# A change to a kernel

A Trainium2 kernel in raw Bass. Each change is traced through the code before it is run; then its result is given, and at the end why.

## The inputs

From the reference program:

~~~python
kernel_name = 'mk_decoder_preln_d2_seqx_r4_00a3cb'
~~~

The reference program's inputs, by name, type and shape:

~~~text
x: float32 [4, 512, 256]
ctx_1024: float32 [4, 1024, 256]
L0_attn_Wq: float32 [256, 256]
L0_attn_bq: float32 [256]
L0_attn_Wk: float32 [256, 256]
L0_attn_bk: float32 [256]
L0_attn_Wv: float32 [256, 256]
L0_attn_bv: float32 [256]
L0_xattn_gamma_media: float32 [256]
L0_xattn_beta_media: float32 [256]
L0_xattn_gamma_lat: float32 [256]
L0_xattn_beta_lat: float32 [256]
L0_xattn_Wq: float32 [256, 1024]
L0_xattn_bq: float32 [1024]
L0_xattn_Wkv: float32 [256, 2048]
L0_xattn_bkv: float32 [2048]
L0_xattn_Wo: float32 [1024, 256]
L0_xattn_bo: float32 [256]
L0_ffn_w1: float32 [1024, 256]
L0_ffn_conv_w: float32 [1024, 1, 3]
L0_ffn_conv_b: float32 [1024]
L0_ffn_w2: float32 [256, 1024]
L1_attn_Wq: float32 [256, 256]
L1_attn_bq: float32 [256]
L1_attn_Wk: float32 [256, 256]
L1_attn_bk: float32 [256]
L1_attn_Wv: float32 [256, 256]
L1_attn_bv: float32 [256]
L1_attn_Wo: float32 [256, 256]
L1_attn_bo: float32 [256]
L1_xattn_Wq: float32 [256, 256]
L1_xattn_bq: float32 [256]
L1_xattn_Wk: float32 [256, 256]
L1_xattn_bk: float32 [256]
L1_xattn_Wv: float32 [256, 256]
L1_xattn_bv: float32 [256]
L1_xattn_Wo: float32 [256, 256]
L1_xattn_bo: float32 [256]
L1_ffn_Wg: float32 [256, 8]
L1_ffn_bg: float32 [8]
L1_ffn_W1: float32 [8, 256, 256]
L1_ffn_b1: float32 [8, 256]
L1_ffn_W2: float32 [8, 256, 256]
L1_ffn_b2: float32 [8, 256]
~~~

## The kernel

This version passes the check below. Parts that the changes do not touch are left out, as marked.

~~~python
import concourse.bass as bass
import numpy as np
from concourse import mybir
from contextlib import ExitStack
F32 = mybir.dt.float32
F16 = mybir.dt.float16
BF16 = mybir.dt.bfloat16
ALU = mybir.AluOpType
ACT = mybir.ActivationFunctionType
AX = mybir.AxisListType
B, S, D = 4, 512, 256
NCTX = 1024
# ... lines 13 to 59 left out
        self.sem = ctx.enter_context(nc.semaphore(name))
        self.per_batch, self.credit = per_batch, credit
    def at(self, b, n):
        return b * self.per_batch + n + self.credit
class Order:
    def __init__(self, eng, sem):
        self.eng, self.sem, self.n = eng, sem, 0
# ... lines 67 to 69 left out
    def wait(self, lag=0):
# ... lines 71 to 74 left out
def decoder(nc, x_dram, ctx_dram, ctxT_dram, w_dram, moe_in, tern_in, col_in, row_in, b2_in, mask_in,
            rope_q_in, rope_k_in, ident_in, ident16_in, out):
    c_ = ExitStack()
    with c_:
        def sb(name, shape, dt=F32):
            return c_.enter_context(nc.sbuf_tensor(name, shape, dt))
        def sig(name, per_batch=0, credit=0):
            return Signal(nc, c_, name, per_batch, credit)
# ... lines 83 to 94 left out
        rope_q = sb("rope_q", [P, 2, S])
# ... lines 96 to 185 left out
        dq = lay.pair([DC, S])
# ... lines 187 to 191 left out
        rt = lay.take([2, 2, S])
# ... lines 193 to 215 left out
        ps = c_.enter_context(nc.psum_tensor("ps", [P, 8, 512], F32))
# ... lines 217 to 251 left out
        g_scale, g_scaled = sig("g_scale", NT), sig("g_scaled", NT)
        g_t, g_quant, gq_t, gq_done = sig("g_t", NT), sig("g_quant", NT), sig("gq_t", NT), sig("gq_done", NT)
        f_mm, f_added = sig("f_mm", NT), sig("f_added", NT)
        lq_mm, lq_hi, lq_lo = sig("lq_mm", 4), sig("lq_hi", 4), sig("lq_lo", 4)
        cr_hi, cr_lo = sig("cr_hi", DC), sig("cr_lo", DC)
# ... lines 257 to 263 stand in the diff
        sh_in = sig("sh_in", 2 * GROUPS * 16)
        b_mm, b_exp, pv_mm = sig("b_mm", 192), sig("b_exp", 192), sig("pv_mm", 8 * 48)
        o_copied = sig("o_copied", 2 * GROUPS)
        lx_mm, lx_added = sig("lx_mm", 2 * NT), sig("lx_added", 2 * NT)
        r_logits, r_onehot, r_oT, r_mT, r_b2 = (sig("r_logits", 1), sig("r_onehot", 1), sig("r_oT", 1),
# ... lines 269 to 276 left out
        def C(name, i=0):
            return col[:, bass.ds(COL[name] + i, 1)]
# ... lines 279 to 302 left out
        class Mode:
# ... lines 304 to 328 left out
            def upto(self, t):
                return min(self.n_scores, self.per_group + LEAD + t)
            def part(self, a):
                g_, r = divmod(a, self.per_group)
                pp, r = divmod(r, NT * self.nch)
# ... lines 334 to 340 stand in the diff
        @block.sync
        def _(sp):
            def load_context(t):
                sp.dma_start(ctx_tok, ctx_dram[bass.ds(t, 1)].rearrange("b (i p) d -> p (b i) d", p=P)).then_inc(c_in.sem, 16)
            sp.sem_inc(x_out.sem, 1)
# ... lines 346 to 356 left out
            for dst, src in [(rope_q, rope_q_in), (rope_k, rope_k_in)]:
# ... lines 358 to 363 left out
            def transpose_hi(b, n, s_, later):
# ... lines 365 to 367 left out
                sp.dma_start_transpose(xpT[s_][0], xq[s_][0]).then_inc(th_in[s_].sem, 16)
            def transpose_lo(b, n, s_):
                sp.wait_ge(s_lo.sem, s_lo.at(b, n + 1))
                sp.dma_start_transpose(xpT[s_][1], xq[s_][1]).then_inc(tl_in[s_].sem, 16)
            for b in range(B):
# ... lines 373 to 377 left out
                for it in range(NTI // 2 - 1):
                    for s_ in range(2):
                        transpose_hi(b, 2 * it + 2 + s_, s_, True)
                        transpose_lo(b, 2 * it + 2 + s_, s_)
# ... lines 382 to 384 left out
                def stack_keys(m_, p_):
                    c, jj = divmod(p_, 4)
                    n = (S, NCTX)[m_]
                    for copy, part in enumerate((0, 0, 1)):
# ... lines 389 to 392 left out
                sp.wait_ge(lq_lo.sem, lq_lo.at(b, 1))
                for p_ in range(2, 4):
                    stack_keys(0, p_)
                sp.wait_ge(lq_lo.sem, lq_lo.at(b, 3))
# ... lines 397 to 426 left out
        def _(pool):
# ... lines 428 to 436 left out
            def key_sum(b, j):
                if j < 2:
                    pool.wait_ge(kp_table.sem, kp_table.at(b, 2 * j + 2))
                else:
                    pool.wait_ge(kp_mul.sem, kp_mul.at(b, 2 * j - 2))
                nc.gpsimd.tensor_tensor(kr[j][:, 0, :], kr[j][:, 0, :], kr[j][:, 1, :], ALU.add).then_inc(kp_sum.sem, 1)
            def key_lo(b, j):
                c, t0 = j // 2, 512 * (j % 2)
                nc.gpsimd.tensor_tensor(dk[1][:, c, t0:t0 + 512], kr[j][:, 0, :], dk[0][:, c, t0:t0 + 512], ALU.subtract)\
                  .then_inc(kp_lo.sem, 1)
            def later_keys(b, j):
                c, t0 = j // 2, 512 * (j % 2)
                for s_ in range(2):
                    pool.wait_ge(kp_raw.sem, kp_raw.at(b, 2 * (j - 2) + s_ + 1))
                    nc.gpsimd.tensor_tensor(kr[j][:, s_, :], kr[j][:, s_, :], rope_k[:, s_, t0:t0 + 512], ALU.mult).then_inc(kp_mul.sem, 1)
                key_sum(b, j)
                pool.wait_ge(kp_sum.sem, kp_sum.at(b, j + 1))
                nc.gpsimd.tensor_copy(dk[0][:, c, t0:t0 + 512], kr[j][:, 0, :]).then_inc(kp_later_hi.sem, 1)
# ... lines 455 to 467 stand in the diff
                for c in range(DC):
                    nc.gpsimd.tensor_copy(crT[0][:, c, :], craw[:, c, :]).then_inc(cr_hi.sem, 1)
                for c in range(DC):
                    pool.wait_ge(cr_hi.sem, cr_hi.at(b, c + 1))
                    nc.gpsimd.tensor_tensor(crT[1][:, c, :], craw[:, c, :], crT[0][:, c, :], ALU.subtract).then_inc(cr_lo.sem, 1)
            def split_experts(b):
                pool.wait_ge(raw_in.sem, raw_in.at(b, 32))
                for k in range(2 * NE):
# ... lines 476 to 479 left out
                    nc.gpsimd.tensor_tensor(ew[:, k, 1, :], raw[k], ew[:, k, 0, :], ALU.subtract).then_inc(ew_lo.sem, 1)
# ... lines 481 to 521 left out
        def _(pe):
            mm = nc.tensor.matmul
            def product(out_, pairs):
                last, n = None, len(pairs)
                for k, ((lh, ll), (rh, rl_)) in enumerate(pairs):
# ... lines 527 to 530 left out
            def first_product(b, k, out_, pairs, y_left, hi_=y_hi, lo_=y_lo):
                for c, ((lh, ll), (rh, rl_)) in enumerate(pairs):
# ... lines 533 to 535 left out
                for c, ((lh, ll), (rh, rl_)) in enumerate(pairs):
# ... lines 537 to 856 left out
            def self_value(b, i):
                if i == 0:
                    pe.wait_ge(lq_lo.sem, lq_lo.at(b, 2 * DC))
# ... lines 860 to 863 left out
            def cross_value(b, i):
                if i == 0:
                    pe.wait_ge(kp_raw.sem, kp_raw.at(b, 4))
                elif i % 2 == 0:
# ... lines 868 to 872 left out
            def key_product(b, j, parts=(0, 1)):
                m, t0 = j // 2, 512 * (j % 2)
                for s_ in parts:
                    if j >= 2 and j + s_ > 2:
                        pe.wait_ge(kp_raw.sem, kp_raw.at(b, 2 * (j - 2) + s_))
                    last = product(ps[:, KEY_BANK[j][s_], :], [(W(("ck", "cks")[s_], c, P * m, P),
                                                                both(crT, slice(None), c, slice(t0, t0 + 512))) for c in range(DC)])
                    last.then_inc(kp_mm.sem, 1)
# ... lines 881 to 885 left out
            def select_k(b, m_, p_):
                if p_ % 4 == 0:
                    split, n = ((lq_lo, 2 * (p_ // 4) + 1), (kp_lo, 1 + 2 * (p_ // 4)))[m_]
                    pe.wait_ge(split.sem, split.at(b, n))
                if p_:
                    pe.wait_ge(k_st.sem, k_st.at(b, 2 * m_ + p_))
# ... lines 892 to 905 stand in the diff
                elif m_:
                    pe.wait_ge(kp_table.sem, kp_table.at(b, 4))
                select(ps[:, 5 + m_, :], dq, 2, p_, 0).then_inc(sel_mm.sem, 1)
            def between_self(b, a):
                if a == 1:
                    self_product(b, 3)
                elif a in SELF_SELECT:
                    if a == SELF_SELECT[0]:
                        select_k(b, 0, 1)
                    select_q(b, 0, SELF_SELECT.index(a) + 1)
                elif a in SELF_VALUE:
# ... lines 917 to 923 stand in the diff
                        select_k(b, 1, 1)
                    select_q(b, 1, CROSS_SELECT.index(a) + 1)
                elif a in CROSS_VALUE:
                    cross_value(b, CROSS_VALUE.index(a))
            def attend(b, m_):
# ... lines 929 to 950 left out
                if m_ == 0:
                    pe.wait_ge(cr_lo.sem, cr_lo.at(b, DC))
                    key_product(b, 0, (0,))
                pe.wait_ge(y_ready.sem, y_ready.at(b, Y_FIRST[3 + 2 * m_] + 1))
                transpose_chunk(1, 1)
                if m_ == 0:
                    key_product(b, 0, (1,))
# ... lines 958 to 972 left out
            def first_query(b):
                for s_, name in enumerate(("cq", "cqs")):
                    for c in range(DC):
                        pe.wait_ge(y_hi.sem, y_hi.at(b, 2 * 4 + c + 1))
                        for part in range(2):
                            mm(ps[:, 2 + s_, :], W(name, c, 0, P)[part], yT[0][:, c, :], start=(c + part == 0), stop=False)
                for s_, name in enumerate(("cq", "cqs")):
                    for c in range(DC):
                        pe.wait_ge(y_lo.sem, y_lo.at(b, 2 * 4 + c + 1))
                        last = mm(ps[:, 2 + s_, :], W(name, c, 0, P)[0], yT[1][:, c, :], start=False, stop=(c == DC - 1))
                last.then_inc(rp_mm.sem, 1)
            def second_query(b):
                pe.wait_ge(kp_table.sem, kp_table.at(b, 2))
                for s_, name in enumerate(("cq", "cqs")):
                    last = product(ps[:, 4 + s_, :], [(W(name, c, P, P), both(yT, slice(None), c)) for c in range(DC)])
                last.then_inc(rp_mm.sem, 1)
            def cross_attention(b):
                key_product(b, 1)
# ... lines 991 to 998 stand in the diff
            def expert_hidden(b, e, par):
                for m in range(DC):
                    last = product(ps[:, 2 * par + m, :],
                                   [(tuple(ewc[:, bass.ds(2 * e * EW + HE * part + D * c + P * m, P)] for part in range(2)),
                                     both(zT, slice(None), c)) for c in range(DC)])
# ... lines 1004 to 1070 left out
        def _(act):
            A = nc.scalar.activation
            for k in range(WCH):
                act.wait_ge(w_in[k].sem, 16)
                A(wh[:, WC * k:WC * k + WC], stage[:, k, :], ACT.Copy).then_inc(w_hi.sem, 1)
            act.wait_ge(const_in.sem, 16 * 5)
            A(b2h[:], b2[:], ACT.Copy).then_inc(b2_hi.sem, 1)
            def load_table(slot, func):
                A(warm[:, slot:slot + 1], col[:, 0:1], func)
            def context_affine(t):
                for n in range(4):
                    act.wait_ge(c_t.sem, c_t.at(t, n + 1))
                    A(caff[:, n, :], ps[:, 4 + n, :], ACT.Identity, bias=C("bm", n % 2), scale=C("gm", n % 2)).then_inc(c_aff.sem, 1)
            def context_hi(t):
                for n in range(4):
                    act.wait_ge(c_aff.sem, c_aff.at(t, n + 1))
                    A(CTX_DST[n // 2][0][:, n % 2, :], caff[:, n, :], ACT.Copy).then_inc(c_hi.sem, 1)
            def next_hi(t):
                for c in range(DC):
                    act.wait_ge(n_t.sem, n_t.at(t, c + 1))
                    A(yT[0][:, c, :], ps[:, 6 + c, :], ACT.Copy).then_inc(n_hi.sem, 1)
# ... lines 1092 to 1095 left out
            def split_hi(b, k, dst, bias=None, only=range(DC)):
                for c in only:
                    act.wait_ge(y_t.sem, y_t.at(b, 2 * k + c + 1))
                    if bias:
                        A(dst[0][:, c, :], ps[:, c, :], ACT.Identity, bias=C(bias, c)).then_inc(y_hi.sem, 1)
                    else:
                        A(dst[0][:, c, :], ps[:, c, :], ACT.Copy).then_inc(y_hi.sem, 1)
            def unit_hi(b, h, par, k, n, bank=7):
                act.wait_ge(u_mm.sem, u_mm.at(b, n + 1))
                if k < 3:
                    A(kT[par][0][:, 512 * k:512 * k + 512], ps[:, bank, :], ACT.Identity, bias=C("xbk", h)).then_inc(u_hi.sem, 1)
                elif k == 3:
                    A(qT[par][0], ps[:, bank, :], ACT.Identity, bias=C("xbq", h)).then_inc(u_hi.sem, 1)
                else:
                    A(v[par][0][:, 4 * (k - 4):4 * (k - 4) + 4, :].rearrange("p a n -> p (a n)"), ps[:, bank, :], ACT.Copy)\
                        .then_inc(u_hi.sem, 1)
            def window_hi(t):
                for j in range(2):
                    act.wait_ge(a_q.sem, a_q.at(t, j + 1))
                    A(aqT[0][:, j, :], aff[:, j, :], ACT.Copy).then_inc(a_hi.sem, 1)
                for j in range(2):
                    act.wait_ge(a_proj.sem, a_proj.at(t, j + 3))
                    A(akT[0][:, j, :], ps[:, K_BANK[j], :], ACT.Identity, bias=C("abk", j)).then_inc(a_hi.sem, 1)
            def window_value_hi(b, j):
                act.wait_ge(av_mm.sem, av_mm.at(b, j + 1))
                if j < 2:
                    A(av[0][:, 2 * j:2 * j + 2, :].rearrange("p a n -> p (a n)"), ps[:, 4 + j, :], ACT.Copy).then_inc(av_hi.sem, 1)
                else:
                    A(av[0][:, NT, :], ps[:, 1, 0:D], ACT.Copy).then_inc(av_hi.sem, 1)
# ... lines 1125 to 1141 left out
            def exps(b, n, i, reused=True):
# ... lines 1143 to 1145 left out
                A(xp[:, i % 2, :], banks(3 * (i % 2), 3), ACT.Exp, bias=nm[:, i:i + 1], scale=-1.0, accum_out=sums[:, i:i + 1]).then_inc(s_exp.sem, 1)
            def scaled_hi(b, n, i, turn=None):
# ... lines 1148 to 1150 left out
                A(xq[i % 2][0], xp[:, i % 2, :], ACT.Copy, scale=rs[:, i:i + 1]).then_inc(s_hi.sem, 1)
            def output_hi(b, h):
                act.wait_ge(o_q.sem, o_q.at(b, h + 1))
                A(oT[0][:, bass.ds(h, 1), :].rearrange("p a n -> p (a n)"), rt_o, ACT.Copy).then_inc(o_hi.sem, 1)
            def last_output_hi(b, k):
                act.wait_ge(o_q.sem, o_q.at(b, XH + k))
                at = slice(D * k, D * k + D)
                A(oT[0][:, XH - 1, at], rt_o[:, at], ACT.Copy).then_inc(o_hi.sem, 1)
# ... lines 1159 to 1175 left out
            def latent(b):
# ... lines 1177 to 1179 left out
                A(CTX_DST[2][0][:, 1, :], ps[:, LAT_AT[1], :], ACT.Identity, bias=C("bl", 1), scale=C("gl", 1)).then_inc(y_hi.sem, 1)
                act.wait_ge(aff_done.sem, aff_done.at(b, 1))
                A(CTX_DST[2][0][:, 0, :], aff[:, 0, :], ACT.Copy).then_inc(y_hi.sem, 1)
# ... lines 1183 to 1187 left out
                for hp_ in range(XH // 2 - 1):
                    for s_ in range(2):
                        head(b, 2 * hp_ + 1 + s_, 1 - s_)
# ... lines 1191 to 1193 left out
            def bitnet(b):
                load_table(1, ACT.Silu)
                split_hi(b, 1, yT)
                def silu(m):
                    act.wait_ge(h_conv.sem, h_conv.at(b, m + 1))
                    A(g[:, m, :], conv[:, m % HB, :], ACT.Silu).then_inc(h_silu.sem, 1)
                for m in range(NM):
                    act.wait_ge(h_mm.sem, h_mm.at(b, m + 1))
                    A(conv[:, m % HB, :], ps[:, H_BANK[m % HB], :], ACT.Identity, bias=C("cb", m), scale=taps[:, 3 * m + 1:3 * m + 2])\
# ... lines 1203 to 1207 left out
                def scaled(i):
                    act.wait_ge(g_scale.sem, g_scale.at(b, i + 1))
                    A(gt[:, i % 2, :], banks(G_BANK[i], 2), ACT.Identity, bias=C("round"),
# ... lines 1211 to 1213 left out
                for j in range(NT):
                    act.wait_ge(gq_t.sem, gq_t.at(b, j + 1))
                    A(gq[:, :, P * j:P * j + P], ps[:, GQ_BANK[j % 2], :].bitcast(F16).rearrange("p (m n) -> p m n", m=NM), ACT.Copy)\
# ... lines 1217 to 1219 left out
            def values_hi(b, n, t, bank):
                act.wait_ge(lv_mm.sem, lv_mm.at(b, n + 1))
                A(v17[:, 2 * t:2 * t + 2, :, 0:LD], ps[:, bank, :].rearrange("p (t h d) -> p t h d", t=2, d=LD), ACT.Copy)\
                    .then_inc(lv_hi.sem, 1)
            def attend(b, m_):
# ... lines 1225 to 1227 left out
                def copy_output(g_):
                    act.wait_ge(pv_mm.sem, pv_mm.at(b, 8 * (mode.step0 + (g_ + 1) * mode.nkt)))
                    A(o32[:, g_ % 2, :], ps[:, 7, :], ACT.Copy).then_inc(o_copied.sem, 1)
                for n in range(mode.tiles):
# ... lines 1232 to 1237 left out
                    A(pr_[:, n % RING, :], ps[:, 4 + n % 3, :], ACT.Exp).then_inc(b_exp.sem, 1)
                split_hi(b, 3 + 2 * m_, yT, bias=("sbv", "cbv")[m_], only=(0,))
                copy_output(GROUPS - 1)
                split_hi(b, 3 + 2 * m_, yT, bias=("sbv", "cbv")[m_], only=(1,))
            def key_hi(b, j):
                act.wait_ge(kp_sum.sem, kp_sum.at(b, j + 1))
                A(dk[0][:, 0, 512 * j:512 * j + 512], kr[j][:, 0, :], ACT.Copy).then_inc(kp_hi.sem, 1)
            def key_raw(b, j, s_):
                act.wait_ge(kp_mm.sem, kp_mm.at(b, 2 * j + s_ + 1))
                A(kr[j][:, s_, :], ps[:, KEY_BANK[j][s_], :], ACT.Identity, bias=C(("cbk", "cbks")[s_], 1)).then_inc(kp_raw.sem, 1)
            def first_query_hi(b):
                act.wait_ge(rp_sum.sem, rp_sum.at(b, 1))
                A(dq[0][:, 0, :], rt[:, 0, 0, :], ACT.Copy).then_inc(rp_hi.sem, 1)
            def self_hi(b, j):
                act.wait_ge(lq_mm.sem, lq_mm.at(b, j + 1))
                c = j // 2
                A((dk[0][:, c, 0:S], dq[0][:, c, :])[j % 2], ps[:, 4 + j, :], ACT.Identity, bias=C(("sbk", "sbq")[j % 2], c))\
                    .then_inc(lq_hi.sem, 1)
            def stacked_k(b, m_, p_):
                act.wait_ge(sel_mm.sem, sel_mm.at(b, 10 * m_ + 2 * p_ + 1))
                n = (S, NCTX)[m_]
                A(ks[:, p_, 0:n], banks(0 if m_ and p_ == 0 else 4, 1 + m_), ACT.Identity, bias=k_pad[:]).then_inc(k_st.sem, 1)
            def stacked_q(b, m_, p_):
                act.wait_ge(sel_mm.sem, sel_mm.at(b, 10 * m_ + (2 * p_ + 2 if p_ < 2 else p_ + 3)))
                A(qs[:, p_, :], ps[:, 5 + m_, :], ACT.Copy, scale=(LD ** -0.5, 1.0)[m_]).then_inc(q_st.sem, 1)
            def self_attention(b):
# ... lines 1264 to 1267 left out
                stacked_k(b, 0, 0)
# ... lines 1269 to 1271 left out
                for p_ in range(1, 8):
                    if p_ == 1:
                        stacked_k(b, 0, 1)
                    stacked_q(b, 0, p_)
                    if p_ == 2:
                        values_hi(b, 0, 0, 6)
                values_hi(b, 1, 1, 7)
                attend(b, 0)
            def cross_attention(b):
                key_hi(b, 0)
# ... lines 1282 to 1289 stand in the diff
                    if 2 <= p_ <= 4:
                        values_hi(b, p_, p_ - 2, 7)
                    if p_ == 1:
                        stacked_k(b, 1, 1)
                    stacked_q(b, 1, p_)
# ... lines 1295 to 1298 left out
            def routed(b):
# ... lines 1300 to 1305 left out
                for e in range(NE):
                    if e == 1:
                        act.wait_ge(r_oT.sem, r_oT.at(b, 1))
                        A(mT[0:NE, :], ps[0:NE, 5, :], ACT.Copy).then_inc(r_mT.sem, 1)
# ... lines 1310 to 1312 left out
                    for m in range(DC):
                        act.wait_ge(e_h.sem, e_h.at(b, 2 * e + m + 1))
                        A(hg[:, e % 2, m, :], ps[:, 2 * (e % 2) + m, :], ACT.Gelu, bias=C("b1", e * DC + m)).then_inc(e_gelu.sem, 1)
# ... lines 1316 to 1325 left out
        def _(dve):
            V = nc.vector
            own = Order(dve, dve_own.sem)
            TT, TS_, STT = V.tensor_tensor, V.tensor_scalar, V.scalar_tensor_tensor
            for signal in (u_lo, e_added, e_split):
                dve.sem_inc(signal.sem, 1)
            def weights_lo(k):
                dve.wait_ge(w_hi.sem, k + 1)
                at = slice(WC * k, WC * k + WC)
                TT(wl[:, at], stage[:, k, :], wh[:, at], ALU.subtract).then_inc(w_lo.sem, 1)
            def ternary(k):
                own.link(TS_(tstage[k], tstage[k], msc[:, k:k + 1], ROUND, ALU.mult, ALU.add))
                own.link(TS_(tstage[k], tstage[k], ROUND, -1.0, ALU.subtract, ALU.max))
                TS_(tern[:, k, :], tstage[k], 1.0, None, ALU.min).then_inc(t_done.sem, 1)
            dve.wait_ge(t_in.sem, 32)
            for k in range(2):
                V.tensor_reduce(wsum[:, k:k + 1], tstage[k], AX.X, ALU.add, apply_absolute_value=True).then_inc(t_sum.sem, 1)
            weights_lo(0)
            dve.wait_ge(t_all.sem, 1)
            own.link(TS_(mw[:], ps[:, 0, 0:2], 1.0 / (D * HID), 1e-5, ALU.mult, ALU.max))
# ... lines 1346 to 1353 left out
            def pair_moments(b, pair, twice=False):
# ... lines 1355 to 1359 left out
                if twice:
                    TS_(ve[:, at], mv[:, at, 1], 1.0 + 1e-5, 1e-10, ALU.mult, ALU.add).then_inc(var_ready.sem, 1)
                else:
                    TS_(ve[:, at], mv[:, at, 1], 1e-5, None, ALU.add).then_inc(var_ready.sem, 1)
            def normalise(b, k, src, dst):
                for i in range(NT):
                    if i % (NT // NORM_PARTS[k]) == 0:
                        dve.wait_ge(rstd_ready.sem, rstd_ready.at(b, NORM_AT[k] + i * NORM_PARTS[k] // NT + 1))
                    TS_(dst[:, i, :], src[:, i, :], mv[:, i, 0:1], rstd[:, i:i + 1], ALU.subtract, ALU.mult).then_inc(y_ready.sem, 1)
            def context_moments(t):
# ... lines 1370 to 1376 left out
                TS_(c_ve[:], c_mv[:, :, 1], 1e-5, None, ALU.add).then_inc(c_var.sem, 1)
            def context_rows(t):
                for i in range(2 * NT):
                    if i % NT == 0:
                        dve.wait_ge(c_rs.sem, c_rs.at(t, i // NT + 1))
                    TS_(ctx_tok[:, i, :], ctx_tok[:, i, :], c_mv[:, i, 0:1], c_rstd[:, i:i + 1], ALU.subtract, ALU.mult)\
                        .then_inc(c_ready.sem, 1)
            def context_lo(t, half):
                for n in range(2 * half, 2 * half + 2):
                    dve.wait_ge(c_hi.sem, c_hi.at(t, n + 1))
                    TT(CTX_DST[half][1][:, n % 2, :], caff[:, n, :], CTX_DST[half][0][:, n % 2, :], ALU.subtract).then_inc(c_lo.sem, 1)
# ... lines 1388 to 1391 left out
            def next_moments(t):
# ... lines 1393 to 1396 left out
                TS_(ve[:], mv[:, :, 1], 1e-5, None, ALU.add).then_inc(n_var.sem, 1)
            def next_rows(t):
                dve.wait_ge(n_rs.sem, n_rs.at(t, 1))
                for i in range(NT):
                    TS_(y[:, i, :], y[:, i, :], mv[:, i, 0:1], rstd[:, i:i + 1], ALU.subtract, ALU.mult).then_inc(n_ready.sem, 1)
            def next_lo(t):
                for c in range(DC):
                    dve.wait_ge(n_hi.sem, n_hi.at(t, c + 1))
                    TT(yT[1][:, c, :], ps[:, 6 + c, :], yT[0][:, c, :], ALU.subtract).then_inc(n_lo.sem, 1)
            def split_lo(b, k, dst, bias=None, only=range(DC)):
                for c in only:
                    dve.wait_ge(y_hi.sem, y_hi.at(b, 2 * k + c + 1))
                    if bias:
                        ins = STT(dst[1][:, c, :], ps[:, c, :], C(bias, c), dst[0][:, c, :], ALU.add, ALU.subtract)
                    else:
                        ins = TT(dst[1][:, c, :], ps[:, c, :], dst[0][:, c, :], ALU.subtract)
                    ins.then_inc(y_lo.sem, 1)
            def add_rows(bias):
                own.link(TT(x[:], x[:], rows4(R(bias)), ALU.add))
# ... lines 1416 to 1427 left out
            def window_lo(t):
                for j in range(2):
                    dve.wait_ge(a_proj.sem, a_proj.at(t, j + 1))
                    TS_(aff[:, j, :], ps[:, Q_BANK[j], :], C("abq", j), float(D) ** -0.5, ALU.add, ALU.mult).then_inc(a_q.sem, 1)
# ... lines 1432 to 1439 left out
            def window_value_lo(b, j):
                dve.wait_ge(av_hi.sem, av_hi.at(b, j + 1))
                if j < 2:
                    TT(av[1][:, 2 * j:2 * j + 2, :].rearrange("p a n -> p (a n)"), ps[:, 4 + j, :],
                       av[0][:, 2 * j:2 * j + 2, :].rearrange("p a n -> p (a n)"), ALU.subtract).then_inc(av_lo.sem, 1)
                else:
                    TT(av[1][:, NT, :], ps[:, 1, 0:D], av[0][:, NT, :], ALU.subtract).then_inc(av_lo.sem, 1)
            def windowed(b):
# ... lines 1448 to 1457 left out
                for half in range(2):
                    dve.wait_ge(a_pthi.sem, a_pthi.at(b, half + 1))
                    at = slice(4 * half, 4 * half + 4)
                    TT(a_pT[1][:, at, :].rearrange("p a n -> p (a n)"), ps[:, 2 + half, :],
                       a_pT[0][:, at, :].rearrange("p a n -> p (a n)"), ALU.subtract).then_inc(a_ptlo.sem, 1)
# ... lines 1463 to 1477 left out
            def maxes(b, n, i):
                dve.wait_ge(s_mm.sem, s_mm.at(b, n + 1))
                s_ = banks(3 * (i % 2), 3)
                TS_(s_, s_, -XS, None, ALU.mult, ALU.min, accum_out=nm[:, i:i + 1]).then_inc(s_max.sem, 1)
            def scale_of(b, n, i):
                dve.wait_ge(s_exp.sem, s_exp.at(b, n + 1))
                own.link(V.reciprocal(rs[:, i:i + 1], sums[:, i:i + 1]))
                TS_(rs[:, i:i + 1], rs[:, i:i + 1], PSC, None, ALU.mult).then_inc(s_rs.sem, 1)
            def scaled_lo(b, n, i, turn=None):
# ... lines 1487 to 1489 left out
                STT(xq[i % 2][1], xp[:, i % 2, :], rs[:, i:i + 1], xq[i % 2][0], ALU.mult, ALU.subtract).then_inc(s_lo.sem, 1)
            def output_full(b, h):
                dve.wait_ge(o_mm.sem, o_mm.at(b, NT * (h + 1)))
                TS_(rt_o, ps[:, 6, :], 1.0 / PSC, C("xbv", h), ALU.mult, ALU.add).then_inc(o_q.sem, 1)
            def output_lo(b, h):
                dve.wait_ge(o_hi.sem, o_hi.at(b, h + 1))
                TT(oT[1][:, bass.ds(h, 1), :].rearrange("p a n -> p (a n)"), rt_o,
                   oT[0][:, bass.ds(h, 1), :].rearrange("p a n -> p (a n)"), ALU.subtract).then_inc(o_lo.sem, 1)
            def last_output_full(b, k):
                dve.wait_ge(o_mm.sem, o_mm.at(b, NT * (XH - 1) + 2 * k + 2))
                at = slice(D * k, D * k + D)
                TS_(rt_o[:, at], ps[:, 2 if k else 6, at], 1.0 / PSC, C("xbv", XH - 1), ALU.mult, ALU.add).then_inc(o_q.sem, 1)
            def last_output_lo(b, k):
                dve.wait_ge(o_hi.sem, o_hi.at(b, XH + k))
                at = slice(D * k, D * k + D)
                TT(oT[1][:, XH - 1, at], rt_o[:, at], oT[0][:, XH - 1, at], ALU.subtract).then_inc(o_lo.sem, 1)
# ... lines 1506 to 1530 left out
            def latent(b):
# ... lines 1532 to 1535 left out
                TS_(aff[:, 0, :], ps[:, LAT_AT[0], :], C("gl", 0), C("bl", 0), ALU.mult, ALU.add).then_inc(aff_done.sem, 1)
# ... lines 1537 to 1539 left out
                for c in (1, 0):
                    TT(CTX_DST[2][1][:, c, :], aff[:, c, :], CTX_DST[2][0][:, c, :], ALU.subtract).then_inc(y_lo.sem, 1)
# ... lines 1542 to 1556 left out
                for k in range(2):
                    dve.wait_ge(xo_mm.sem, xo_mm.at(b, k + 1))
                    src = ps[:, 0:2, 0:D] if k else ps[:, 7, :].rearrange("p (a n) -> p a n", a=2)
                    TT(x[:, 2 * k:2 * k + 2, :], src, x[:, 2 * k:2 * k + 2, :], ALU.add).then_inc(xo_added.sem, 1)
                    centred(b, k)
            def centred(b, k):
# ... lines 1563 to 1570 left out
                TS_(ve[:, at], mv[:, at, 1], 1e-5, None, ALU.add).then_inc(var_ready.sem, 1)
                for i in range(2 * k, 2 * k + 2):
                    own.mark(TS_(y[:, i, :], x[:, i, :], mv[:, i, 0:1], None, ALU.subtract))
                own.wait()
                own.mark(V.tensor_reduce(quant[:, 0, 0, at], y[:, at, :], AX.X, ALU.max, apply_absolute_value=True))
            def scales(slots, src, scale_of_w=None, ready=None):
                am, ri, sc, iv = (slots[:, r] for r in range(4))
                own.link(V.tensor_reduce(am, src, AX.X, ALU.max, apply_absolute_value=True))
                own.link(TS_(ri, am, 1e-5, 1.0 / 127.0, ALU.max, ALU.mult))
# ... lines 1580 to 1586 left out
                own.mark(TS_(iv, ri, scale_of_w, None, ALU.mult))
                return iv
            def bitnet(b):
# ... lines 1590 to 1592 left out
                own.link(TT(am, am, rstd[:], ALU.mult))
                own.link(TS_(inv, am, 1e-5, 1.0 / 127.0, ALU.max, ALU.mult))
                own.link(V.reciprocal(sc, inv))
                own.link(TT(sc, sc, rstd[:], ALU.mult))
                for i in range(NT + 1):
                    if i < NT:
                        own.mark(TS_(y[:, i, :], y[:, i, :], sc[:, i:i + 1], ROUND, ALU.mult, ALU.add))
                    if i:
                        own.wait(1 if i < NT else 0)
                        TS_(y[:, i - 1, :], y[:, i - 1, :], ROUND, inv[:, i - 1:i], ALU.subtract, ALU.mult).then_inc(y_ready.sem, 1)
                split_lo(b, 1, yT)
                def before_tap(m):
                    dve.wait_ge(h_mid.sem, h_mid.at(b, m + 1))
                    dst = conv[:, m % HB, 1:S]
                    own.mark(STT(dst, ps[:, H_BANK[m % HB], 0:S - 1], taps[:, 3 * m:3 * m + 1], dst, ALU.mult, ALU.add))
                def after_tap(m):
                    dst = conv[:, m % HB, 0:S - 1]
                    STT(dst, ps[:, H_BANK[m % HB], 1:S], taps[:, 3 * m + 2:3 * m + 3], dst, ALU.mult, ALU.add).then_inc(h_conv.sem, 1)
# ... lines 1611 to 1619 left out
                def quantise(i):
# ... lines 1621 to 1624 left out
                    TS_(gi[:, q, :], gt[:, q, :], ROUND, None, ALU.subtract).then_inc(g_quant.sem, 1)
                def add_tile(j, iv):
                    dve.wait_ge(f_mm.sem, f_mm.at(b, j + 1))
                    own.wait()
                    STT(x[:, j, :], ps[:, F_BANK[j % 2], 0:D], iv, x[:, j, :], ALU.mult, ALU.add).then_inc(f_added.sem, 1)
# ... lines 1630 to 1648 left out
            def max_slot(b, mode, a):
# ... lines 1650 to 1654 left out
                if (a + 1) % mode.per_group == 0:
# ... lines 1656 to 1660 left out
                    else:
                        last = TS_(nm32[:, g_ % 2], by_ch[0], 1.0, None, ALU.mult)
                    last.then_inc(nm_done.sem, 1)
            def shift_split(b, mode, g_):
# ... lines 1665 to 1669 left out
                own.link(TS_(dst, src, 1.0 / 64.0, None, ALU.mult))
                STT(dst, src, sh_lo[0:32], dst, ALU.mult, ALU.subtract).then_inc(sl_free.sem, 1)
# ... lines 1672 to 1676 left out
            def outputs(b, mode, g_):
# ... lines 1678 to 1684 left out
                TT(y[:, :, d0:d0 + D // GROUPS].rearrange("p i (j d) -> p i j d", d=LD), o[:, :, :, 0:LD],
                   rl[:].unsqueeze(3).to_broadcast([P, NT, LH // GROUPS, LD]), ALU.mult)\
                    .then_inc((sl_free if g_ < GROUPS - 1 else y_ready).sem, 1)
            def key_table(b, j, s_):
                dve.wait_ge(kp_mm.sem, kp_mm.at(b, 2 * j + s_ + 1))
                STT(kr[j][:, s_, :], ps[:, KEY_BANK[j][s_], :], C(("cbk", "cbks")[s_], 0), rope_k[:, s_, 512 * j:512 * j + 512],
                    ALU.add, ALU.mult).then_inc(kp_table.sem, 1)
# ... lines 1692 to 1701 stand in the diff
                dve.wait_ge(rp_mul.sem, rp_mul.at(b, 1))
                TT(r_[:, 0, :], r_[:, 0, :], r_[:, 1, :], ALU.add).then_inc(rp_sum.sem, 1)
            def first_query_lo(b):
                dve.wait_ge(rp_hi.sem, rp_hi.at(b, 1))
                TT(dq[1][:, 0, :], rt[:, 0, 0, :], dq[0][:, 0, :], ALU.subtract).then_inc(rp_lo.sem, 1)
            def attend(b, m_):
                mode = MODES[m_]
                for a in range(mode.upto(0)):
# ... lines 1710 to 1717 stand in the diff
                        shift_split(b, mode, GROUPS - 1)
                    if mode.output_after(2 * t) is not None:
                        outputs(b, mode, mode.output_after(2 * t))
                    slots(b, mode, mode.upto(2 * t + 1), mode.upto(2 * t + 2))
                    if 2 * t + 1 == mode.last_shift:
# ... lines 1723 to 1728 left out
                for c in range(DC):
                    split_lo(b, 3 + 2 * m_, yT, bias=("sbv", "cbv")[m_], only=(c,))
                    if m_ == 0:
                        key_table(b, 0, c)
                for i in range(NT + 1):
                    if i < NT:
                        dve.wait_ge(lx_mm.sem, lx_mm.at(b, NT * m_ + i + 1))
                        TT(x[:, i, :], ps[:, TILE_BANK[i], 0:D], x[:, i, :], ALU.add).then_inc(lx_added.sem, 1)
# ... lines 1737 to 1742 left out
            def self_lo(b, j):
                dve.wait_ge(lq_hi.sem, lq_hi.at(b, j + 1))
                c = j // 2
                hi, lo = (t[:, c, 0:S] for t in (dk, dq)[j % 2])
                STT(lo, ps[:, 4 + j, :], C(("sbk", "sbq")[j % 2], c), hi, ALU.add, ALU.subtract).then_inc(lq_lo.sem, 1)
            def first_q(b, m_):
                dve.wait_ge(sel_mm.sem, sel_mm.at(b, 10 * m_ + 2))
                TS_(qs[:, 0, :], ps[:, 5 + m_, :], (LD ** -0.5, 1.0)[m_], None, ALU.mult).then_inc(q_st.sem, 1)
# ... lines 1751 to 1757 left out
                attend(b, 0)
            def cross_attention(b):
                normalise(b, 3, x, y)
                first_key_lo(b)
# ... lines 1762 to 1768 stand in the diff
                attend(b, 1)
            def split_hidden(b, e, par):
                dve.wait_ge(e_gelu.sem, e_gelu.at(b, 2 * e + 2))
                own.link(V.tensor_copy(hgT[par][0], hg[:, par, :, :]))
                TT(hgT[par][1], hg[:, par, :, :], hgT[par][0], ALU.subtract).then_inc(e_split.sem, 1)
            def add_expert(b, e, par):
                dve.wait_ge(e_y.sem, e_y.at(b, e + 1))
                for i in range(NT):
                    last = STT(x[:, i, :], ps[:, OUT_BANK[e] + i // 2, D * (i % 2):D * (i % 2) + D],
                               lg[:, 4, i, bass.ds(e, 1)], x[:, i, :], ALU.mult, ALU.add)
                last.then_inc(e_added.sem, 1)
                dve.wait_ge(e_added.sem, e_added.at(b, e + 1))
            def routed(b):
# ... lines 1782 to 1784 left out
                own.link(TT(lg[:, 0], ps[:, 2, 0:NT * NE].rearrange("p (t e) -> p t e", t=NT), rows4(R("bg", NE)), ALU.add))
                own.link(V.tensor_reduce(lg[:, 1, :, 0], lg[:, 0], AX.X, ALU.max))
                own.link(TT(lg[:, 2], lg[:, 0], lg[:, 1, :, 0:1].to_broadcast([P, NT, NE]), ALU.is_ge))
                own.link(TT(lg[:, 3], lg[:, 2], rows4(R("order", NE)), ALU.mult))
# ... lines 1789 to 1792 left out
                for e in range(NE):
                    if e < NE - 1:
                        split_hidden(b, e + 1, (e + 1) % 2)
                    if e == 0:
                        dve.wait_ge(r_b2.sem, r_b2.at(b, 1))
                        own.link(TT(x[:], banks(6, 2).rearrange("p (a n) -> p a n", a=NT), x[:], ALU.add))
# ... lines 1799 to 1805 left out
                    elif e == 1:
                        next_moments(b + 1)
                    elif e == 2:
                        next_rows(b + 1)
                    elif e == 4:
                        next_lo(b + 1)
                    elif e in (3, 5):
# ... lines 1813 to 1822 left out
            for kind, r_ in ((0, 0), (0, 1), (1, 2), (2, 0), (2, 2), (3, 1)):
                dst = sel[:, kind].rearrange("p j (e d r) -> p j e d r", e=2, d=LD)[:, :, :, :, r_]
                TS_(dst, src, 1.0, None, ALU.mult).then_inc(sel_set.sem, 1)
            dve.wait_ge(const_in.sem, 16 * 5)
            own.mark(TS_(taps[:], col[:, COL["cw"]:COL["cw"] + 3 * NM], mw[:, 0:1], None, ALU.mult))
            pad = ident[:].rearrange("p (e h n) -> p h e n", e=2, h=2)
            own.mark(V.tensor_reduce(sh_lo[:], pad[:, 0, :, HC], AX.X, ALU.add))
            own.link(V.tensor_reduce(k_pad[:], pad[:, 1, :, HC], AX.X, ALU.add))
            own.link(TT(k_pad[:], k_pad[:], sh_lo[:], ALU.subtract))
            own.link(TS_(k_pad[:], k_pad[:], 64.0, None, ALU.mult))
            TS_(ks[:, 4, :], ks[:, 4, :], k_pad[:], None, ALU.mult).then_inc(pad_made.sem, 1)
            second = ident[:].rearrange("p (e n) -> p e n", n=16)[:, 0:2, 8:16]
            own.link(V.tensor_reduce(sh_lo[:], second, AX.XY, ALU.add))
            own.link(TS_(sh_lo[:], sh_lo[:], 1.0 / 64.0, None, ALU.mult))
            dve.wait_ge(b2_hi.sem, 1)
            TT(b2l[:], b2[:], b2h[:], ALU.subtract).then_inc(w_lo.sem, 1)
# ... lines 1839 to 1863 left out
    for p_ in range(4):
# ... lines 1865 to 1875 left out
def kernel(**inputs):
# ... lines 1877 to 1890 left out
    cbq, cbk = i["L1_xattn_bq"], i["L1_xattn_bk"]
# ... lines 1892 to 1914 left out
~~~

## The check

Each version is built for the chip and then run in the instruction-level simulator with its race detector on. The run must end, and the outputs must be finite and agree with the reference within bounds. A version can fail by a data race, a semaphore race, a deadlock, NaN or inf, wrong values, a read of memory that it has not written, or a refusal by the build. The simulator fills memory that was never written with NaN and refuses most reads of bytes that still belong to an earlier tile.

## Change 1, to the kernel above

~~~diff
--- before.py
+++ after.py
@@ -257,7 +257,8 @@
         kp_mm, kp_table, kp_raw, kp_mul, kp_sum = (sig("kp_mm", 8), sig("kp_table", 4), sig("kp_raw", 4), sig("kp_mul", 4),
                                                    sig("kp_sum", 4))
         kp_hi, kp_first_lo, kp_later_hi, kp_lo = sig("kp_hi", 2), sig("kp_first_lo", 1), sig("kp_later_hi", 2), sig("kp_lo", 3)
-        rp_mm, rp_mul, rp_sum, rp_hi, rp_lo = sig("rp_mm", 2), sig("rp_mul", 2), sig("rp_sum", 2), sig("rp_hi", 2), sig("rp_lo", 2)
+        rp_mm, rp_mul, rp_sum, rp_hi, rp_lo = sig("rp_mm", 2), sig("rp_mul", 1), sig("rp_sum", 1), sig("rp_hi", 1), sig("rp_lo", 1)
+        rq_raw, rq_mul, rq_sum, rq_hi, rq_lo = sig("rq_raw", 2), sig("rq_mul", 1), sig("rq_sum", 1), sig("rq_hi", 1), sig("rq_lo", 1)
         lv_mm, lv_hi = sig("lv_mm", 6), sig("lv_hi", 6)
         ones_set = sig("ones_set", 1)
         sl_mm, sl_free, nm_done = sig("sl_mm", 2 * 112), sig("sl_free", 110), sig("nm_done", 2 * GROUPS)
@@ -334,7 +335,7 @@
                 i, ch = divmod(r, self.nch)
                 return g_, pp, i, ch
         SELF_SELECT, SELF_VALUE = (2, 4, 6, 7, 8, 9, 10), (3, 5, 11, 12)
-        CROSS_SELECT, CROSS_VALUE, CROSS_KEY = (3, 7, 11, 13, 14, 15, 16), (5, 6, 8, 9, 10, 12, 18, 19), (1, 2, 4)
+        CROSS_SELECT, CROSS_VALUE, CROSS_KEY = (3, 7, 11, 13, 14, 15, 16), (5, 6, 8, 9, 10, 12, 18, 19), (0, 1, 2, 4)
         MODES = [Mode(0, 1, 0, 0, 0), Mode(1, 2, 39, 40, 64)]
         assert [m.n_slots for m in MODES] == [39, 71]
         block = c_.enter_context(nc.Block())
@@ -455,13 +456,17 @@
                 pool.wait_ge(kp_later_hi.sem, kp_later_hi.at(b, j - 1))
                 key_lo(b, j)
             def finish_second_query(b):
-                pool.wait_ge(rp_mul.sem, rp_mul.at(b, 2))
                 r_ = rt[:, 1]
-                nc.gpsimd.tensor_tensor(r_[:, 0, :], r_[:, 0, :], r_[:, 1, :], ALU.add).then_inc(rp_sum.sem, 1)
-                pool.wait_ge(rp_sum.sem, rp_sum.at(b, 2))
-                nc.gpsimd.tensor_copy(dq[0][:, 1, :], r_[:, 0, :]).then_inc(rp_hi.sem, 1)
-                pool.wait_ge(rp_hi.sem, rp_hi.at(b, 2))
-                nc.gpsimd.tensor_tensor(dq[1][:, 1, :], r_[:, 0, :], dq[0][:, 1, :], ALU.subtract).then_inc(rp_lo.sem, 1)
+                for s_ in range(2):
+                    pool.wait_ge(rq_raw.sem, rq_raw.at(b, s_ + 1))
+                    last = nc.gpsimd.tensor_tensor(r_[:, s_, :], r_[:, s_, :], rope_q[:, s_, :], ALU.mult)
+                last.then_inc(rq_mul.sem, 1)
+                pool.wait_ge(rq_mul.sem, rq_mul.at(b, 1))
+                nc.gpsimd.tensor_tensor(r_[:, 0, :], r_[:, 0, :], r_[:, 1, :], ALU.add).then_inc(rq_sum.sem, 1)
+                pool.wait_ge(rq_sum.sem, rq_sum.at(b, 1))
+                nc.gpsimd.tensor_copy(dq[0][:, 1, :], r_[:, 0, :]).then_inc(rq_hi.sem, 1)
+                pool.wait_ge(rq_hi.sem, rq_hi.at(b, 1))
+                nc.gpsimd.tensor_tensor(dq[1][:, 1, :], r_[:, 0, :], dq[0][:, 1, :], ALU.subtract).then_inc(rq_lo.sem, 1)
             def split_context(b):
                 pool.wait_ge(craw_in.sem, craw_in.at(b, 16))
                 pool.wait_ge(sl_free.sem, sl_free.at(b, 1))
@@ -892,14 +897,14 @@
                 elif m_:
                     pe.wait_ge(kp_first_lo.sem, kp_first_lo.at(b, 1))
                 if m_ and p_ == 1:
-                    pe.wait_ge(rp_mul.sem, rp_mul.at(b, 2))
+                    pe.wait_ge(rq_raw.sem, rq_raw.at(b, 2))
                 bank = 0 if m_ and p_ == 0 else 4
                 for ch in range(1 + m_):
                     last = select(ps[:, bank + ch, :], dk, 0, p_, 512 * ch)
                 last.then_inc(sel_mm.sem, 1)
             def select_q(b, m_, p_):
                 if p_ % 4 == 0:
-                    split, n = ((lq_lo, 2 * (p_ // 4) + 2), (rp_lo, 1 + p_ // 4))[m_]
+                    split, n = ((lq_lo, 2 * (p_ // 4) + 2), ((rp_lo, rq_lo)[p_ // 4], 1))[m_]
                     pe.wait_ge(split.sem, split.at(b, n))
                 if p_:
                     pe.wait_ge(q_st.sem, q_st.at(b, LH // 2 * m_ + p_))
@@ -917,7 +922,7 @@
                     self_value(b, SELF_VALUE.index(a))
             def between_cross(b, a):
                 if a in CROSS_KEY:
-                    n = CROSS_KEY.index(a) + 1
+                    n = CROSS_KEY.index(a)
                     key_product(b, 2 + n // 2, (n % 2,))
                 elif a in CROSS_SELECT:
                     if a == CROSS_SELECT[0]:
@@ -991,8 +996,6 @@
                 transpose_y(b, 4)
                 first_query(b)
                 second_query(b)
-                pe.wait_ge(kp_table.sem, kp_table.at(b, 4))
-                key_product(b, 2, (0,))
                 select_k(b, 1, 0)
                 select_q(b, 1, 0)
                 attend(b, 1)
@@ -1282,8 +1285,11 @@
                 split_hi(b, 4, yT)
                 key_hi(b, 1)
                 first_query_hi(b)
+                act.wait_ge(rp_mm.sem, rp_mm.at(b, 2))
+                for s_, name in enumerate(("cbq", "cbqs")):
+                    A(rt[:, 1, s_, :], ps[:, 4 + s_, :], ACT.Identity, bias=C(name, 1)).then_inc(rq_raw.sem, 1)
+                stacked_k(b, 1, 0)
                 key_raw(b, 2, 0)
-                stacked_k(b, 1, 0)
                 key_raw(b, 2, 1)
                 key_raw(b, 3, 0)
                 for p_ in range(1, 8):
@@ -1692,10 +1698,10 @@
             def first_key_lo(b):
                 dve.wait_ge(kp_hi.sem, kp_hi.at(b, 1))
                 TT(dk[1][:, 0, 0:512], kr[0][:, 0, :], dk[0][:, 0, 0:512], ALU.subtract).then_inc(kp_first_lo.sem, 1)
-            def rotate_query(b, m):
-                dve.wait_ge(rp_mm.sem, rp_mm.at(b, m + 1))
+            def rotate_first_query(b):
+                dve.wait_ge(rp_mm.sem, rp_mm.at(b, 1))
                 for s_, name in enumerate(("cbq", "cbqs")):
-                    last = STT(rt[:, m, s_, :], ps[:, (2, 4)[m] + s_, :], C(name, m), rope_q[:, s_, :], ALU.add, ALU.mult)
+                    last = STT(rt[:, 0, s_, :], ps[:, 2 + s_, :], C(name, 0), rope_q[:, s_, :], ALU.add, ALU.mult)
                 last.then_inc(rp_mul.sem, 1)
             def first_query_sum(b):
                 r_ = rt[:, 0]
@@ -1710,8 +1716,6 @@
                     slots(b, mode, a, a + 1)
                     if m_ == 0 and a < 2:
                         self_lo(b, 2 + a)
-                    elif m_ == 1 and a == 0:
-                        rotate_query(b, 1)
                 for t in range(mode.steps):
                     slots(b, mode, mode.upto(2 * t), mode.upto(2 * t + 1))
                     if 2 * t == mode.last_shift:
@@ -1762,7 +1766,7 @@
                 split_lo(b, 4, yT)
                 for s_ in range(2):
                     key_table(b, 1, s_)
-                rotate_query(b, 0)
+                rotate_first_query(b)
                 first_query_sum(b)
                 first_query_lo(b)
                 first_q(b, 1)
~~~

### Trace

1. The hunks, in order.
 - Signals: `rp_mul`, `rp_sum`, `rp_hi` and `rp_lo` drop from 2 to 1 per batch. `rp_mm` stays at 2. New: `rq_raw` (2) and `rq_mul`, `rq_sum`, `rq_hi`, `rq_lo` (1 each).
 - `CROSS_KEY` gains slot 0.
 - Pool `finish_second_query`: now multiplies `rt[:,1]` by `rope_q`, then sums and splits, on the `rq_*` signals.
 - PE `select_k(1,1)` waits on `rq_raw` 2, and `select_q(1,4)` on `rq_lo` 1.
 - `between_cross`: `n = CROSS_KEY.index(a)`.
 - PE `cross_attention`: the `kp_table` 4 wait and `key_product(b, 2, (0,))` go.
 - ACT: evacuates banks 4 and 5 into `rt[:,1]`; `stacked_k(1,0)` moves before `key_raw(2,0)`.
 - DVE: `rotate_query` becomes first-half only, and its second call in `attend` goes.

2. Signal counts. `rp_mul`: one increment in `rotate_first_query`, waited at(b,1). `rp_sum`: one in `first_query_sum`, waited by `first_query_hi`. `rp_hi`: one from ACT. `rp_lo`: one from `first_query_lo`, waited by `select_q(1,0)`. For `rq_raw`, two ACT increments match 2. `rq_mul`, `rq_sum`, `rq_hi` and `rq_lo` each get one Pool increment. With `at(b,n) = b*per_batch+n`, batch 3 waits `rq_raw` at 3*2+2 = 8, and total increments are 8. `rp_mm` gets two PE increments, waited at 1 by DVE and 2 by ACT. Every printed count agrees. The Trainium skill gives 256 semaphores per core; five are added, and the total lies in left-out lines, so it cannot be formed.

3. `select_q` index: `((rp_lo, rq_lo)[p_ // 4], 1)` is evaluated for p_ = 0 and 4 only. These pick `rp_lo` 1 and `rq_lo` 1. In the m_ = 0 call the tuple is built too; p_//4 is 0 or 1, so no index error.

4. Key products. `CROSS_KEY` = (0,1,2,4) gives n = 0,1,2,3, hence (j,s) = (2,0), (2,1), (3,0), (3,1). Four products remain, so `kp_mm` reaches 8. The waits: (2,0) none, (2,1) `kp_raw` 1, (3,0) 2, (3,1) 3. Slot 0 is in none of `CROSS_SELECT` or `CROSS_VALUE`.

5. Does the removed `kp_table` 4 wait leave (2,0) overwriting a bank that DVE still reads in `key_table(1,1)`? PE now runs `select_k(1,0)`, then `select_q(1,0)`, whose branch `elif m_: pe.wait_ge(kp_table.sem, kp_table.at(b, 4))` is taken for p_ = 0. `attend(b, 1)` comes after it on the same queue, so the same wait still precedes (2,0). The number in `KEY_BANK[2]` is left out. Its chain of `kp_raw` waits protects each later product from the previous one.

6. `select_k(1,0)` writes banks 0 and 1 and now issues without that earlier wait. Could bank 0 or 1 be a bank of `key_table(1)`? Before it PE passed `kp_first_lo` 1, which DVE raises before `key_table(1,0)`, so that wait alone would not cover it. However `first_query` waits `y_hi` and `y_lo`, and `second_query` waits `kp_table` 2. If `KEY_BANK[1]` held 0 or 1, this would race. The printed code offers evidence: transposes and `split_hi(b, 4, yT)` use banks `ps[:, c, :]` = 0 and 1 after `key_product(b, 1)` has been issued, without a printed wait for `key_table(1)`, and `key_table(1)` itself follows `split_lo(4)` on DVE. The y_t transposes would destroy the product, so banks 0 and 1 cannot be key-1 banks. Banks 2 and 3 belong to `first_query` and 4, 5 to `second_query`, leaving 6 and 7, which fits `select_q` into bank 6 under `kp_table` 4. And reuse of 0 and 1 after `split_lo(4)` is covered by `first_query`'s `y_lo` waits, through 2*4+2.

7. Banks 4 and 5. PE writes them in `second_query`; `rp_mm` 2 comes after its last matmul. ACT waits for it, reads each bank, and raises `rq_raw` after each. PE's next printed write there is `select_k(1,1)` at slot 3, behind `rq_raw` 2. DVE no longer reads them. The guard thus follows the new reader.

8. `rt[:,1]` between ACT and Pool. ACT writes slice s_ with increment s_+1; Pool waits s_+1, multiplies in place. The sum waits `rq_mul` 1, incremented only by the s_ = 1 multiply. Is the s_ = 0 multiply finished then? The Trainium skill says each Q7 core runs its queue in strict FIFO and that completion needs all eight cores' writes drained; both multiplies cover the same partitions per core, so the second's completion follows the first's on each. The copy and subtract have `rq_sum` and `rq_hi`. All operands are in SBUF, none in PSUM, which Pool cannot access.

9. Is `rt[:,1]` free when ACT writes earlier than DVE did? The previous batch's Pool subtraction raised its `rq_lo`, met by PE at `select_q(1,4)` before that batch went on. `rt` comes from `lay`, whose aliases are left out. At `rp_mm` 2, PE has consumed `y_lo` of product 4, which follows `normalise(b, 3, x, y)`, hence self attention is over on DVE and PE. `rt[:,0]`, used by DVE, is disjoint.

10. `rope_q` on Pool. The DMA's semaphore line is left out. If it is one of the five of `const_in`, ACT waited `16 * 5` at its start and `rq_raw` carries that to Pool; if only DVE waited, Pool's `kp_table` waits carry DVE's start-up waits. A fresh unordered read is not shown.

11. Deadlock. ACT needs `kp_sum` 2, `rp_sum` 1, `rp_mm` 2, then `sel_mm` 11, then `kp_mm` 5. PE supplies `rp_mm` 2 after `kp_table` 2, then 11 after `kp_first_lo`, then 12 after `rp_lo` 1 and `kp_table` 4. DVE supplies these without waiting on ACT beyond `kp_hi`, `y_hi` and `rp_hi`, all earlier in ACT's list. Had `stacked_k(1,0)` remained after `key_raw(2,0)`, slot 0's scores would need `k_st` while ACT awaited slot 0's product; the swap removes that cycle. At slot 1 PE waits `kp_raw` 1, which ACT gives after slot 0. At slot 3, `k_st` 3 and `rq_raw` 2 are already due. Pool's `finish_second_query` needs only work preceding slot 0.

12. Whether PE's `attend` calls `between_cross` at a = 0 lies in left-out lines; no printed line excludes it. DVE's dropped call has no other printed consumer.

13. Values: ACT Identity with bias `cbq`/`cbqs` index 1, scale 1, then the Pool multiply gives (x + bias)*rope, as the old instruction did.

14. The riskiest new access is (2,0) without its own wait, closed by `select_q(1,0)`'s `kp_table` 4; next is `rt[:,1]`, closed by `rp_mm` 2 and `rq_raw`. Remaining doubt is in unseen aliases and the slot-0 call. The forecast is a pass.

Verdict before the run: it passes the check (chance of passing: 80 in 100).

### Result

The version passed the check. It also gave the right result on a Trainium2 chip.

## Why change 1 passed

A near version failed with a semaphore race:

~~~text
SemaphoreRace: Pool (I-1077) increments semaphore 224:rp_lo from 1 to 2 and is not ordered after PE (I-5094)'s wait for it >= 1, which can be met by DVE (I-26319) (incremented it to 1) and also by this update: on hardware the wait may pass after either.
~~~

From that version to this one (the hunks that bear on the fault; 2 others are left out):

~~~diff
--- before.py
+++ after.py
@@ -258,6 +258,6 @@
                                                    sig("kp_sum", 4))
         kp_hi, kp_first_lo, kp_later_hi, kp_lo = sig("kp_hi", 2), sig("kp_first_lo", 1), sig("kp_later_hi", 2), sig("kp_lo", 3)
-        rp_mm, rp_mul, rp_sum, rp_hi, rp_lo = sig("rp_mm", 2), sig("rp_mul", 2), sig("rp_sum", 2), sig("rp_hi", 2), sig("rp_lo", 2)
-        rq_raw = sig("rq_raw", 2)
+        rp_mm, rp_mul, rp_sum, rp_hi, rp_lo = sig("rp_mm", 2), sig("rp_mul", 1), sig("rp_sum", 1), sig("rp_hi", 1), sig("rp_lo", 1)
+        rq_raw, rq_mul, rq_sum, rq_hi, rq_lo = sig("rq_raw", 2), sig("rq_mul", 1), sig("rq_sum", 1), sig("rq_hi", 1), sig("rq_lo", 1)
         lv_mm, lv_hi = sig("lv_mm", 6), sig("lv_hi", 6)
         ones_set = sig("ones_set", 1)
@@ -461,11 +461,11 @@
                     pool.wait_ge(rq_raw.sem, rq_raw.at(b, s_ + 1))
                     last = nc.gpsimd.tensor_tensor(r_[:, s_, :], r_[:, s_, :], rope_q[:, s_, :], ALU.mult)
-                last.then_inc(rp_mul.sem, 1)
-                pool.wait_ge(rp_mul.sem, rp_mul.at(b, 2))
-                nc.gpsimd.tensor_tensor(r_[:, 0, :], r_[:, 0, :], r_[:, 1, :], ALU.add).then_inc(rp_sum.sem, 1)
-                pool.wait_ge(rp_sum.sem, rp_sum.at(b, 2))
-                nc.gpsimd.tensor_copy(dq[0][:, 1, :], r_[:, 0, :]).then_inc(rp_hi.sem, 1)
-                pool.wait_ge(rp_hi.sem, rp_hi.at(b, 2))
-                nc.gpsimd.tensor_tensor(dq[1][:, 1, :], r_[:, 0, :], dq[0][:, 1, :], ALU.subtract).then_inc(rp_lo.sem, 1)
+                last.then_inc(rq_mul.sem, 1)
+                pool.wait_ge(rq_mul.sem, rq_mul.at(b, 1))
+                nc.gpsimd.tensor_tensor(r_[:, 0, :], r_[:, 0, :], r_[:, 1, :], ALU.add).then_inc(rq_sum.sem, 1)
+                pool.wait_ge(rq_sum.sem, rq_sum.at(b, 1))
+                nc.gpsimd.tensor_copy(dq[0][:, 1, :], r_[:, 0, :]).then_inc(rq_hi.sem, 1)
+                pool.wait_ge(rq_hi.sem, rq_hi.at(b, 1))
+                nc.gpsimd.tensor_tensor(dq[1][:, 1, :], r_[:, 0, :], dq[0][:, 1, :], ALU.subtract).then_inc(rq_lo.sem, 1)
             def split_context(b):
                 pool.wait_ge(craw_in.sem, craw_in.at(b, 16))
@@ -905,5 +905,5 @@
             def select_q(b, m_, p_):
                 if p_ % 4 == 0:
-                    split, n = ((lq_lo, 2 * (p_ // 4) + 2), (rp_lo, 1 + p_ // 4))[m_]
+                    split, n = ((lq_lo, 2 * (p_ // 4) + 2), ((rp_lo, rq_lo)[p_ // 4], 1))[m_]
                     pe.wait_ge(split.sem, split.at(b, n))
                 if p_:
~~~

The easiest place to break was the readiness of the first query's low part, which PE awaits in `select_q(b, 1, 0)`. Before the change, Pool's second increment of `rp_lo` followed `rotate_query(b, 1)`, which DVE issued inside `attend` after `slots(b, mode, a, a + 1)` for a = 0. Those scores likely come from PE work queued after that wait (the slot code is left out), so Pool's increment came after the wait.

Now Pool is started by ACT's `rq_raw`. ACT needs `rp_mm` 2, which PE raises in `second_query`, before `select_q(1,0)`. So Pool may finish before PE passes its wait, and nothing orders Pool's subtraction against DVE's `first_query_lo`.

The near version kept one semaphore for both. Its message names Pool I-1077 taking `rp_lo` from 1 to 2, unordered after PE I-5094's wait for >= 1, which DVE I-26319 should meet. Counting Pool's increment, PE could read `dq[1][:, 0, :]` too early.

This version gives Pool its own name, `.then_inc(rq_lo.sem, 1)`, and selects `((rp_lo, rq_lo)[p_ // 4], 1)`. The wait on `rp_lo` can then be met in its batch only by DVE. The rule is that an increment which can also meet a wait, but which the wait did not count, must be ordered after the wait or after the increments that it counted.

The trace in hindsight. Step 2 (with step 3) decided it: each new signal has a single incrementing engine and matching totals. It counted but never asked why the old shared `rp_lo` became unsafe, so the lost DVE ordering went unnamed, and step 14 ranked other accesses as riskiest.

Step 11 is unproven in "without waiting on ACT beyond `kp_hi`, `y_hi` and `rp_hi`": `normalise(b, 3, x, y)` also waits on `rstd_ready`, whose producer is not printed. It also passes over `kp_lo` 1, which `select_k(1,0)` awaits before `kp_first_lo`.

Step 6 missed the same wait. Pool raises `kp_lo` in `key_lo`; if its first increment is for key 1 (the call is left out), it follows `key_sum(b, 1)` and so `kp_table` 4, and "this would race" does not hold even for banks 0 and 1.

Steps 6, 9, 10 and 12 rested on left-out lines: the key banks, the aliases of `rt`, the `rope_q` load and the slot 0 call. The pass shows no race or hang there in the simulator, and the chip run gave the right result.

To carry over. When a producer's start moves to an earlier trigger on another engine, check whether its increments of a shared semaphore are still ordered after lower-valued waits meant for a different engine's increment, or after that increment itself, not only whether the totals match.
